# A change to a kernel

A Trainium2 kernel in Tile for eight cores. Each change is traced through the code before it is run; then its result is given, and at the end why.

## The inputs

From the reference program:

~~~python
kernel_name = 'mk_seq_postln_d1_jaxref_r8_e687d2'
_drawn_inputs = setup_float32
def setup_float32(seed: int=0):
    np.random.seed(seed)
    _w = jnp.asarray
    def _L0_attn_setup():
        import jax, jax.numpy as jnp
        import numpy as np
        DIM = 128
        HEADS = 16
        HEAD_DIM = DIM // HEADS
        FEAT = 32
        B, N = (4, 512)
        def _elu1(x):
            return jnp.where(x > 0, x + 1.0, jnp.exp(x))
        key = jax.random.key(0)
        k_x, k_qkv, k_proj, k_wo, k_bo = jax.random.split(key, 5)
        x = jax.random.normal(k_x, (B, N, DIM), dtype=jnp.float32)
        w_qkv = jax.random.normal(k_qkv, (DIM, 3 * DIM), dtype=jnp.float32) * (1.0 / np.sqrt(DIM))
        proj_matrix = jax.random.normal(k_proj, (HEADS, HEAD_DIM, FEAT), dtype=jnp.float32) * (1.0 / np.sqrt(HEAD_DIM))
        w_out = jax.random.normal(k_wo, (DIM, DIM), dtype=jnp.float32) * (1.0 / np.sqrt(DIM))
        b_out = jax.random.normal(k_bo, (DIM,), dtype=jnp.float32) * 0.01
        return {'x': x, 'w_qkv': w_qkv, 'proj_matrix': proj_matrix, 'w_out': w_out, 'b_out': b_out}
    _L0_attn_in = _L0_attn_setup()
    def _L0_ffn_setup():
        import jax, jax.numpy as jnp
        import numpy as np
        B, S, H, F, E = (4, 256, 128, 512, 8)
        key = jax.random.key(0)
        ks = jax.random.split(key, 8)
        s = 1.0 / np.sqrt(H)
        sf = 1.0 / np.sqrt(F)
        return {'x': jax.random.normal(ks[0], (B, S, H), jnp.float32), 'wr': jax.random.uniform(ks[1], (H, E), jnp.float32, -s, s), 'br': jax.random.uniform(ks[2], (E,), jnp.float32, -s, s), 'w1': jax.random.uniform(ks[3], (E, H, F), jnp.float32, -s, s), 'b1': jax.random.uniform(ks[4], (E, F), jnp.float32, -s, s), 'w2': jax.random.uniform(ks[5], (E, F, H), jnp.float32, -sf, sf), 'b2': jax.random.uniform(ks[6], (E, H), jnp.float32, -sf, sf)}
    _L0_ffn_in = _L0_ffn_setup()
    _d = {'L0_attn_x': _L0_attn_in['x'], 'L0_attn_w_qkv': _L0_attn_in['w_qkv'], 'L0_attn_proj_matrix': _L0_attn_in['proj_matrix'], 'L0_attn_w_out': _L0_attn_in['w_out'], 'L0_attn_b_out': _L0_attn_in['b_out'], 'L0_ffn_wr': _L0_ffn_in['wr'], 'L0_ffn_br': _L0_ffn_in['br'], 'L0_ffn_w1': _L0_ffn_in['w1'], 'L0_ffn_b1': _L0_ffn_in['b1'], 'L0_ffn_w2': _L0_ffn_in['w2'], 'L0_ffn_b2': _L0_ffn_in['b2']}
    _x0 = _d['L0_attn_x']
    _d['L0_attn_x'] = jax.random.normal(jax.random.fold_in(jax.random.key(0), 1), (4, 1024, 128), dtype=_x0.dtype)
    del _x0
    return _d
def setup_float32(seed=0):
    import zlib
    import numpy as np
    out = dict(_drawn_inputs(seed))
    spreads = {}
    factors = {'L0_ffn_b1': 3.144}
    for name, (base, spread) in spreads.items():
        noise = np.random.default_rng([zlib.crc32(name.encode()), seed]).standard_normal(out[name].shape)
        drawn = base * np.exp(spread * noise) if base else spread * noise
        out[name] = jnp.asarray(drawn.astype(out[name].dtype))
    for name, factor in factors.items():
        out[name] = (out[name] * factor).astype(out[name].dtype)
    return out
def setup_inputs():
    return {k: jnp.asarray(v).astype(jnp.bfloat16) for k, v in setup_float32(0).items()}
~~~

## The kernel

This version passes the check below.

~~~python
import ml_dtypes
import numpy as np
from concourse import bass, mybir
from concourse.libnrt import (
    TRN2_NUM_CORES_PER_NODE,
    PhysicalAddress,
    get_dma_mask_from_physical,
    logical_to_physical_core_id,
)
NODE = TRN2_NUM_CORES_PER_NODE
BF = mybir.dt.bfloat16
FH = mybir.dt.float16
F32 = mybir.dt.float32
ALU = mybir.AluOpType
ACTF = mybir.ActivationFunctionType
AX = mybir.AxisListType
E, CAP = 8, 64
OFF = 1024.0
EPS_HI = float(np.float32(1e-8).astype(ml_dtypes.bfloat16))
EPS_LO = float(np.float32(1e-8 - EPS_HI).astype(ml_dtypes.bfloat16))
def input_shard_spec():
    return {"L0_attn_x": (("core_a", "core_b"), "hbm", None)}
def _const_c():
    p = np.arange(128)
    m64 = (p[:, None] // 32 == (np.arange(64)[None, :] % 32) // 8).astype(np.float32)
    return m64.astype(ml_dtypes.bfloat16)
def _const_d():
    p = np.arange(128)
    tri = (p[:, None] < p[None, :]).astype(np.float32) - OFF * np.eye(128)
    e64 = (p[:, None] == 0) * np.tile(np.arange(8) * 64.0, 2)[None, :]
    ind4 = np.zeros((128, 512))
    for r in range(4):
        ind4[32 * r : 32 * r + 4] = np.kron(np.eye(4), np.ones((1, 128)))
    return np.concatenate([tri, e64, ind4], 1).astype(ml_dtypes.bfloat16)
def _const_fh():
    iota = np.tile(np.arange(512) - OFF, (128, 1))
    return np.concatenate([iota, np.eye(128)], 1).astype(np.float16)
def _const_f32():
    p = np.arange(128)
    return (np.arange(8)[None, :] * 64.0 + (p % 64)[:, None] - OFF).astype(np.float32)
def kernel(tc, ins, outs):
    nc = tc.nc
    out = outs[0]
    x = ins["L0_attn_x"]
    cc_d = nc.inline_tensor(_const_c(), name="ccd")
    cd_d = nc.inline_tensor(_const_d(), name="cdd")
    cfh_d = nc.inline_tensor(_const_fh(), name="cfhd")
    cf32_d = nc.inline_tensor(_const_f32(), name="cf32d")
    V, S, G, T = nc.vector, nc.scalar, nc.gpsimd, nc.tensor
    PE, ACT, DVE = mybir.EngineType.PE, mybir.EngineType.Activation, mybir.EngineType.DVE
    POOL = mybir.EngineType.Pool
    with tc.sbuf_pool(name="sb", bufs=1) as sb, tc.psum_pool(name="ps", bufs=1) as ps:
        def st(shape, dt, name):
            return sb.tile(shape, dt, name=name)
        def bank(b, shape, name, dt=F32):
            return ps.tile(shape, dt, name=name, tag=f"B{b}", bufs=1)
        kvp = st([128, 4, 64], BF, "kvp")
        kvrx = st([128, 4, 64], BF, "kvrx")
        mine = [st([128, 2, 128], BF, f"mine{g}") for g in range(2)]
        every = [st([128, 8, 2, 128], BF, f"every{g}") for g in range(2)]
        with tc.collective(
            replica_groups=[list(range(8))], shared_outs=[kvrx[:], every[0][:], every[1][:]], sems=3
        ) as cc, tc.manual_schedule(engines={PE, ACT, DVE, POOL}):
            s_kv, *s_out = cc.sems
            x_sb = st([128, 4, 128], BF, "x_sb")
            wqkv = st([128, 384], BF, "wqkv")
            proj = st([128, 32], BF, "proj")
            m64 = st([128, 64], BF, "m64")
            hmask = st([128, 16], BF, "hmask")
            iwr = st([128, 136], BF, "iwr")
            cd = st([128, 656], BF, "cd")
            cen = st([128, 128], BF, "cen")
            cfh = st([128, 640], FH, "cfh")
            pcol = st([128, 8], F32, "pcol")
            wo = st([128, 128], BF, "wo")
            brow = st([128, 2, 136], BF, "brow")
            bcol = st([128, 1], BF, "bcol")
            br_sb = st([128, 8], BF, "br_sb")
            w1 = st([128, 8, 512], BF, "w1")
            w2 = st([128, 8, 4, 128], BF, "w2")
            b1 = st([128, 8, 128], BF, "b1")
            b2b = st([128, 8, 128], BF, "b2b")
            ones = st([128, 128], BF, "ones")
            one0 = st([128, 128], BF, "one0")
            m1 = st([128, 1], F32, "m1")
            one01 = st([128, 128], BF, "one01")
            epsr = st([128, 1], BF, "epsr")
            vaug = st([128, 4, 4, 64], BF, "vaug")
            zer = st([128, 128], BF, "zer")
            ident = iwr[:, 8:136]
            wr = st([128, 8], BF, "wr")
            wrl = st([128, 8], BF, "wrl")
            nc.sync.dma_start(out=x_sb[:], in_=x.rearrange("b (p i) d -> p (b i) d", p=128))
            nc.scalar.dma_start(out=wqkv[:], in_=ins["L0_attn_w_qkv"][:, :])
            nc.sync.dma_start(out=proj[:], in_=ins["L0_attn_proj_matrix"].rearrange("h d f -> (h d) f"))
            nc.scalar.dma_start(out=m64[:], in_=cc_d[:, :])
            S.preload_act_table_set("natural_log_exp_and_others")
            V.memset(one0[:], 0.0)
            V.memset(one0[0:1, :], 1.0)
            V.memset(ones[:], 1.0)
            V.memset(ident, 0.0)
            G.affine_select(
                out=ident, in_=ident, compare_op=ALU.not_equal, fill=1.0, base=0,
                pattern=[[-1, 128]], channel_multiplier=1,
            )
            G.memset(hmask[:], 1.0)
            G.affine_select(
                out=hmask[:], in_=hmask[:], compare_op=ALU.is_ge, fill=0.0, base=0,
                pattern=[[-8, 16]], channel_multiplier=1,
            )
            G.affine_select(
                out=hmask[:], in_=hmask[:], compare_op=ALU.is_ge, fill=0.0, base=7,
                pattern=[[8, 16]], channel_multiplier=-1,
            )
            V.memset(m1[:], -1.0)
            V.memset(vaug[:, :, :, 32:64], 1.0)
            V.memset(zer[:], 0.0)
            V.memset(br_sb[:], 0.0)
            V.memset(brow[:], 0.0)
            V.memset(b1[:], 0.0)
            V.memset(one01[:], 0.0)
            V.memset(one01[0:2, :], 1.0)
            V.memset(epsr[:], EPS_LO)
            V.memset(epsr[0:1, :], EPS_HI)
            nc.sync.dma_start(out=wo[:], in_=ins["L0_attn_w_out"][:, :])
            nc.sync.dma_start(out=wr[:], in_=ins["L0_ffn_wr"][:, :])
            nc.sync.dma_start(out=bcol[:], in_=ins["L0_attn_b_out"].rearrange("(p o) -> p o", o=1))
            nc.sync.dma_start(out=w1[:], in_=ins["L0_ffn_w1"].rearrange("e h f -> h e f"))
            nc.sync.dma_start(
                out=brow[0:1, :, 8:136],
                in_=ins["L0_attn_b_out"].rearrange("(o u p) -> o u p", o=1, u=1).to_broadcast([1, 2, 128]),
            )
            nc.sync.dma_start(out=br_sb[0:1, :], in_=ins["L0_ffn_br"].rearrange("(o p) -> o p", o=1))
            nc.sync.dma_start(out=cd[:], in_=cd_d[:, :])
            nc.sync.dma_start(out=b1[0:4, 0:5, :], in_=ins["L0_ffn_b1"][0:5, :].rearrange("e (k m) -> k e m", k=4))
            tri = cd[:, 0:128]
            e64 = cd[:, 128:144].rearrange("p (j e) -> p j e", j=2)
            ind4 = cd[:, 144:656].rearrange("p (k c) -> p k c", k=4)
            iota = cfh[:, 0:512]
            identh = cfh[:, 512:640]
            def fill(tile_ap, src=ones, stop=False):
                T.matmul(tile_ap, lhsT=one0[:], rhs=src[:].unsqueeze(1).to_broadcast([128, 4, 128]), start=True, stop=stop)
            def q4(t):
                return t[:].rearrange("p (a b) -> p a b", a=4)
            kps = []
            for i in range(4):
                kp = bank(i, [128, 512], f"kp{i}")
                fill(q4(kp), stop=(i == 3))
                kps.append(kp)
            bd = st([128, 512], BF, "bd")
            def mkbd(eng, lo, hi):
                eng.tensor_tensor(
                    bd[:, 32 * lo : 32 * hi].rearrange("p (h f) -> p h f", h=hi - lo),
                    proj[:].unsqueeze(1).to_broadcast([128, hi - lo, 32]),
                    hmask[:, lo:hi].unsqueeze(2).to_broadcast([128, hi - lo, 32]),
                    ALU.mult,
                )
            mkbd(G, 0, 8)
            G.tensor_scalar(cen[:], ident, -1.0 / 128, None, ALU.add)
            xT = st([128, 512], BF, "xT")
            xT_ps = [bank(4, [128, 256], "xT_ps0", BF), bank(7, [128, 256], "xT_ps1", BF)]
            for i in range(4):
                T.transpose(xT_ps[i // 2][:, i % 2 * 128 : i % 2 * 128 + 128], x_sb[:, (0, 2, 1, 3)[i], :], ident)
            V.tensor_copy(xT[:, 0:256], xT_ps[0][:])
            S.copy(xT[:, 256:512], xT_ps[1][:])
            mkbd(V, 8, 16)
            kT = st([128, 512], BF, "kT")
            qT = st([128, 512], BF, "qT")
            kT_ps = [bank(5 + h, [128, 256], f"kT_ps{h}") for h in range(2)]
            T.matmul(kps[3][:, 0:128], lhsT=one0[:], rhs=ones[:], start=True, stop=True)
            for h in range(2):
                c = slice(256 * h, 256 * h + 256)
                T.matmul(kT_ps[h][:], lhsT=wqkv[:, 128:256], rhs=xT[:, c], start=True, stop=True)
            V.tensor_copy(kT[:, 0:256], kT_ps[0][:])
            S.copy(kT[:, 256:512], kT_ps[1][:])
            v_ps = bank(7, [128, 4, 4, 32], "v_ps")
            def vproj(q):
                T.matmul(v_ps[:, q, :, :], lhsT=xT[:, q * 128 : (q + 1) * 128], rhs=wqkv[:, 256:384], start=True, stop=True)
            for q in range(4):
                vproj(q)
            S.copy(vaug[:, :, :, 0:32], v_ps[:])
            qT_ps = bank(4, [128, 512], "qT_ps")
            def kproj(i):
                T.matmul(kps[i][:], lhsT=kT[:, i * 128 : (i + 1) * 128], rhs=bd[:], start=False, stop=True)
            kproj(0)
            T.matmul(qT_ps[:], lhsT=wqkv[:, 0:128], rhs=xT[:], start=True, stop=True)
            V.tensor_copy(qT[:], qT_ps[:])
            kproj(1)
            fill(q4(kps[3]))
            kproj(2)
            kproj(3)
            def ex(pp, nm):
                e_ = st([128, 512], BF, nm + "e")
                S.activation(e_[:], pp[:], ACTF.Exp, bias=m1[:])
                return e_
            def elu(e_, pp, nm):
                r_ = st([128, 512], BF, nm + "r")
                V.scalar_tensor_tensor(r_[:], e_[:], 1.0, pp[:], ALU.min, ALU.max)
                return r_
            wps = bank(6, [128, 2, 128], "woT_ps", BF)
            T.transpose(wps[:, 0, :], wo[:], ident)
            woT = st([128, 128], BF, "woT")
            wrc_ps = bank(7, [128, 8], "wrc_ps")
            T.matmul(wrc_ps[:], lhsT=cen[:], rhs=wr[:], start=True, stop=True)
            kes = [ex(kps[i], f"k{i}") for i in range(4)]
            wrcf = st([128, 8], F32, "wrcf")
            S.copy(wrcf[:], wrc_ps[:])
            G.tensor_copy(iwr[:, 0:8], wrcf[:])
            G.tensor_tensor(wrl[:], wrcf[:], iwr[:, 0:8], ALU.subtract)
            kel = [elu(kes[i], kps[i], f"k{i}") for i in range(4)]
            kv_ps = bank(5, [128, 4, 64], "kv_ps")
            T.matmul(kv_ps[:], lhsT=one0[:], rhs=zer[:].unsqueeze(1).to_broadcast([128, 2, 128]), start=True, stop=False)
            def kvacc(i):
                for g in range(4):
                    T.matmul(
                        kv_ps[:, g, :],
                        lhsT=kel[i][:, g * 128 : (g + 1) * 128],
                        rhs=vaug[:, i, g, :],
                        start=False,
                        stop=(i == 3 and g == 3),
                    )
            qps = []
            def qfill(g, b):
                qps.append(bank(b, [128, 512], f"qp{g}"))
                fill(q4(qps[g]))
            def qproj(g):
                T.matmul(qps[g][:], lhsT=bd[:, g * 128 : (g + 1) * 128], rhs=qT[:], start=False, stop=True)
            qfill(0, 0)
            qproj(0)
            kvacc(0)
            qfill(1, 1)
            kvacc(1)
            qproj(1)
            kvacc(2)
            qfill(2, 7)
            kvacc(3)
            qproj(2)
            qfill(3, 2)
            qproj(3)
            wox = st([128, 136], BF, "wox")
            sbr = st([128, 8], F32, "sbr")
            qes = [ex(qps[0], "q0")]
            S.copy(woT[:], wps[:, 0, :])
            misc_ps = bank(6, [128, 32], "misc_ps")
            T.matmul(misc_ps[:, 0:8], lhsT=woT[:], rhs=iwr[:, 0:8], start=True, stop=False)
            T.matmul(misc_ps[:, 0:8], lhsT=woT[:], rhs=wrl[:], start=False, stop=True)
            T.matmul(misc_ps[:, 16:24], lhsT=one0[:], rhs=br_sb[:], start=True, stop=True)
            T.matmul(misc_ps[0:1, 24:32], lhsT=bcol[:], rhs=iwr[:, 0:8], start=True, stop=False)
            T.matmul(misc_ps[0:1, 24:32], lhsT=bcol[:], rhs=wrl[:], start=False, stop=True)
            qes += [ex(qps[g], f"q{g}") for g in range(1, 4)]
            qel = [elu(qes[0], qps[0], "q0")]
            S.copy(brow[0:1, 0, 0:8], misc_ps[0:1, 24:32])
            S.copy(brow[0:1, 1, 0:8], misc_ps[0:1, 24:32])
            S.copy(wox[:, 0:8], misc_ps[:, 0:8])
            S.copy(sbr[:], misc_ps[:, 16:24])
            V.tensor_tensor(kvp[:], kv_ps[:], m64[:].unsqueeze(1).to_broadcast([128, 4, 64]), ALU.mult)
            nc.scalar.dma_start(out=w2[:], in_=ins["L0_ffn_w2"].rearrange("e (k p) h -> p e k h", k=4))
            nc.scalar.dma_start(out=b2b[:], in_=ins["L0_ffn_b2"][:, :].unsqueeze(0).to_broadcast([128, 8, 128]))
            qel += [elu(qes[g], qps[g], f"q{g}") for g in range(1, 3)]
            q3r = st([128, 512], BF, "q3r")
            for h in range(2):
                c = slice(256 * h, 256 * h + 256)
                V.scalar_tensor_tensor(q3r[:, c], qes[3][:, c], 1.0, qps[3][:, c], ALU.min, ALU.max)
            qel.append(q3r)
            def phys(arm, r):
                return logical_to_physical_core_id(
                    arm.logical % NODE - arm.logical % 8 + r, arm.node_id_4, trn_type="TRN2"
                )
            n_kv = None
            for arm in tc.SwitchCoreId([mybir.EngineType.Pool], n=4 * NODE):
                pd = phys(arm, (arm.logical % 8) ^ 1)
                mask = get_dma_mask_from_physical(arm.pa.phys, pd)
                pa = PhysicalAddress.from_phys(pd)
                cc.remote_dma(
                    kvrx[:], kvp[:], remote_sem=s_kv, pid=pa.pnc, routing_id=arm.pa.rid, dma_engine_mask=mask
                )
                cnt = bin(mask).count("1")
                assert n_kv in (None, cnt)
                n_kv = cnt
            cc.wait_inc(s_kv, n_kv, acquire=[kvrx[:]])
            kvs = st([128, 4, 64], BF, "kvs")
            G.tensor_tensor(kvs[:], kvp[:], kvrx[:], ALU.add)
            nc.sync.dma_start(out=cfh[:], in_=cfh_d[:, :])
            nc.sync.dma_start(out=pcol[:], in_=cf32_d[:, :])
            for r in range(1, 4):
                nc.sync.dma_start(
                    out=b1[32 * r : 32 * r + 4, 4 + r, :], in_=ins["L0_ffn_b1"][4 + r, :].rearrange("(k m) -> k m", k=4)
                )
            nd = [bank(3, [128, 2, 256], "nd0"), bank(4, [128, 2, 256], "nd1")]
            for _ in range(1):
                fill(nd[0][:].rearrange("p a (b c) -> p (a b) c", b=2), ones, stop=True)
            for h in range(2):
                fill(nd[h][:].rearrange("p a (b c) -> p (a b) c", b=2), zer)
                T.matmul(nd[h][:, 0, :], lhsT=one01[:], rhs=epsr[:].to_broadcast([128, 256]), start=False, stop=False)
            G.tensor_copy(wox[:, 8:136], wo[:])
            def ndacc(h):
                for d in range(2):
                    for g in range(4):
                        T.matmul(
                            nd[h][32 * g : 32 * g + 32, d, :],
                            lhsT=kvs[:, g, 32 * (1 - d) : 32 * (1 - d) + 32],
                            rhs=qel[g][:, 256 * h : 256 * h + 256],
                            start=False,
                            stop=(d == 1),
                            tile_position=(0, 32 * g),
                        )
            y_pss = [bank(6, [128, 2, 136], "y_ps0"), bank(5, [128, 2, 136], "y_ps1")]
            def yinit(g):
                T.matmul(y_pss[g][:], lhsT=one0[:], rhs=brow[:], start=True, stop=False)
                for j in range(2):
                    i = 2 * g + j
                    T.matmul(y_pss[g][:, j, :], lhsT=xT[:, i * 128 : i * 128 + 128], rhs=iwr[:], start=False, stop=False)
                    T.matmul(y_pss[g][:, j, 0:8], lhsT=xT[:, i * 128 : i * 128 + 128], rhs=wrl[:], start=False, stop=False)
            for h in range(2):
                ndacc(h)
            yinit(0)
            yinit(1)
            cs = bank(0, [128, 304], "cs")
            cums = [cs[:, 16 * g : 16 * g + 16].rearrange("p (j e) -> p j e", j=2) for g in range(2)]
            cnt = cs[:, 32:48]
            slotB_ps = cs[:, 48:304]
            dmy = bank(7, [128, 512], "dmy")
            for _ in range(2):
                fill(q4(dmy), stop=True)
            z = [st([128, 256], F32, f"z{h}") for h in range(2)]
            aT = st([128, 512], BF, "aT")
            for h in range(2):
                S.activation(z[h][:], nd[h][:, 0, :], ACTF.Ln)
            for h in range(2):
                S.activation(z[h][:], z[h][:], ACTF.Exp, scale=-1.0)
                V.tensor_tensor(aT[:, 256 * h : 256 * h + 256], nd[h][:, 1, :], z[h][:], ALU.mult)
                for j in range(2):
                    i = 2 * h + j
                    T.matmul(y_pss[h][:, j, :], lhsT=aT[:, i * 128 : i * 128 + 128], rhs=wox[:], start=False, stop=(j == 1))
            eps5 = st([128, 1], F32, "eps5")
            V.memset(eps5[:], 1e-5)
            def rsq(o, i):
                S.activation(o, i, ACTF.Abs_reciprocal_sqrt, bias=eps5[:])
            h_pss = {}
            def hinit(e, b, reps=1):
                h_pss[e] = bank(b, [128, 4, 128], f"h_ps{e}")
                for n in range(reps):
                    T.matmul(h_pss[e][:], lhsT=b1[:, e, :], rhs=ind4, start=True, stop=(n < reps - 1))
            def hinit4(es, bs):
                for e, b in zip(es, bs):
                    h_pss[e] = bank(b, [128, 4, 128], f"h_ps{e}")
                for e in es:
                    r = slice(32 * (e - 4), 32 * (e - 4) + 32)
                    T.matmul(
                        h_pss[e][:], lhsT=b1[r, e, :], rhs=ind4[r, :, :], start=True, stop=False,
                        tile_position=(32 * (e - 4), 0),
                    )
            x1 = st([128, 4, 128], BF, "x1")
            oh = st([128, 4, 8], BF, "oh")
            stats = st([128, 4, 6], F32, "stats")
            mv = st([128, 4, 2], F32, "mv")
            rstd = st([128, 4], F32, "rstd")
            nmr = st([128, 4], F32, "nmr")
            slot = st([128, 4], F32, "slot")
            sc = st([128, 4, 8], F32, "sc")
            mx = st([128, 4], F32, "mx")
            P = st([128, 4, 512], BF, "P")
            xg = st([128, 8, 2, 64], BF, "xg")
            slotB = st([128, 256], FH, "slotB")
            slot16 = st([128, 4], FH, "slot16")
            sbrb = sbr[:].unsqueeze(1).to_broadcast([128, 2, 8])
            def gsl(g):
                return slice(2 * g, 2 * g + 2)
            def bn(g):
                for j in range(2):
                    V.bn_stats(stats[:, 2 * g + j, :], y_pss[g][:, j, 8:136])
            def ag(g):
                for j in range(2):
                    V.bn_aggr(mv[:, 2 * g + j, :], stats[:, 2 * g + j, :])
                rsq(rstd[:, gsl(g)], mv[:, gsl(g), 1])
            def r_sc(g, j):
                i = 2 * g + j
                V.scalar_tensor_tensor(sc[:, i, :], y_pss[g][:, j, 0:8], rstd[:, i : i + 1], sbr[:], ALU.mult, ALU.add)
            def r_max(g):
                V.tensor_reduce(mx[:, gsl(g)], sc[:, gsl(g), :], AX.X, ALU.max)
            def r_oh(g):
                sl = gsl(g)
                V.tensor_tensor(oh[:, sl, :], sc[:, sl, :], mx[:, sl].unsqueeze(2).to_broadcast([128, 2, 8]), ALU.is_ge)
                T.matmul(cums[g], lhsT=one0[:], rhs=e64, start=True, stop=False)
                T.matmul(cums[g], lhsT=tri, rhs=oh[:, sl, :], start=False, stop=False)
                T.matmul(cums[g][:, 1, :], lhsT=ones[:], rhs=oh[:, 2 * g, :], start=False, stop=True)
            def r_nmr(g):
                V.scalar_tensor_tensor(nmr[:, gsl(g)], mv[:, gsl(g), 0], -1.0, rstd[:, gsl(g)], ALU.mult, ALU.mult)
            def r_x1(i):
                g, j = divmod(i, 2)
                S.activation(x1[:, i, :], y_pss[g][:, j, 8:136], ACTF.Identity, bias=nmr[:, i : i + 1], scale=rstd[:, i : i + 1])
            def r_slot(g):
                V.tensor_reduce(slot[:, gsl(g)], cums[g], AX.X, ALU.min)
                G.tensor_copy(slot16[:, gsl(g)], slot[:, gsl(g)])
            def mkP(i, c=slice(0, 512)):
                V.tensor_scalar(P[:, i, c], iota[:, c], slot[:, i : i + 1], None, ALU.is_equal)
            S.preload_act_table_set("abs_reciprocal_sqrt_and_small")
            hinit(0, 3, 5)
            hinit(2, 4)
            bn(0)
            ag(0)
            bn(1)
            ag(1)
            r_nmr(0)
            r_sc(0, 0)
            r_sc(0, 1)
            r_nmr(1)
            r_max(0)
            r_sc(1, 0)
            r_oh(0)
            r_sc(1, 1)
            hinit(3, 1)
            for i in range(4):
                r_x1(i)
            S.preload_act_table_set("gelu_and_others")
            r_max(1)
            r_slot(0)
            r_oh(1)
            mkP(0)
            r_slot(1)
            mkP(1)
            hinit(1, 6)
            lo, hi = slice(0, 256), slice(256, 512)
            xg0 = bank(7, [128, 512], "xg0")
            T.matmul(xg0[:], lhsT=x1[:, 0, :], rhs=P[:, 0, :], start=True, stop=False)
            for c in (lo, hi):
                for i in (2, 3):
                    mkP(i, c)
            T.matmul(xg0[:], lhsT=x1[:, 1, :], rhs=P[:, 1, :], start=False, stop=True)
            for e, n in ((0, 2), (2, 6)):
                S.copy(xg[:, e : e + n, 0, :], xg0[:, 64 * e : 64 * (e + n)].rearrange("p (e c) -> p e c", e=n))
            xg1 = bank(2, [128, 512], "xg1")
            def xgm(c, e0, parts):
                for j in range(2):
                    T.matmul(xg1[:, c], lhsT=x1[:, 2 + j, :], rhs=P[:, 2 + j, c], start=(j == 0), stop=(j == 1))
                for n in parts:
                    V.tensor_copy(xg[:, e0 : e0 + n, 1, :], xg1[:, 64 * e0 : 64 * (e0 + n)].rearrange("p (e c) -> p e c", e=n))
                    e0 += n
            def mkslotB():
                for i in range(4):
                    g, j = divmod(i, 2)
                    T.matmul(
                        slotB_ps[64 * g : 64 * g + 64, j * 128 : j * 128 + 128],
                        lhsT=slot16[:, i : i + 1].to_broadcast([128, 64]), rhs=identh, start=True, stop=True,
                    )
                for j in range(2):
                    T.matmul(
                        cnt.rearrange("p (g e) -> p g e", g=2),
                        lhsT=ones[:], rhs=oh[:, j : 4 : 2, :], start=(j == 0), stop=(j == 1),
                    )
            xgm(lo, 0, (1, 3))
            mkslotB()
            pT = st([128, 8, 256], BF, "pT")
            y_sb = st([128, 8, 128], BF, "y_sb")
            ges, fps = {}, {}
            def H(e):
                ges[e] = sb.tile([128, 4, 128], BF, name=f"ge{e}", tag="ge", bufs=8)
                for k in range(4):
                    T.matmul(
                        h_pss[e][:, k, :], lhsT=w1[:, e, k * 128 : k * 128 + 128], rhs=xg[:, e, :, :],
                        start=False, stop=(k == 3),
                    )
                S.activation(ges[e][:], h_pss[e][:], ACTF.Gelu)
            def finit(es, b):
                f = bank(b, [128, len(es), 128], f"f_ps{es[0]}")
                for n, e in enumerate(es):
                    fps[e] = (f, n, es)
            def Fm(e):
                f, n, es = fps[e]
                for k in range(4):
                    T.matmul(f[:, n, :], lhsT=ges[e][:, k, :], rhs=w2[:, e, k, :], start=(k == 0), stop=(k == 3))
                if e == es[-1]:
                    V.tensor_tensor(y_sb[:, es[0] : e + 1, :], f[:], b2b[:, es[0] : e + 1, :], ALU.add)
            def mkpT(es):
                for e in es:
                    V.tensor_scalar(pT[:, e, :], slotB[:], pcol[:, e : e + 1], None, ALU.is_equal)
            o_pss = {}
            def oinit(i, b):
                o_pss[i] = bank(b, [128, 128], f"o_ps{i}")
                T.matmul(o_pss[i][:], lhsT=ident, rhs=x1[:, i, :], start=True, stop=False)
            def U(j):
                for e in range(8):
                    for g in range(2):
                        r = slice(64 * g, 64 * g + 64)
                        T.matmul(
                            o_pss[2 * g + j][:],
                            lhsT=pT[r, e, j * 128 : j * 128 + 128],
                            rhs=y_sb[r, e, :],
                            start=False,
                            stop=(e == 7),
                        )
            H(0)
            V.tensor_copy(slotB[:], slotB_ps)
            xgm(hi, 4, (4,))
            H(1)
            cmax = st([1, 1], F32, "cmax")
            over = st([1, 1], mybir.dt.int32, "over")
            V.tensor_reduce(cmax[:], cnt[0:1, :], AX.X, ALU.max)
            mkpT([0, 1, 2, 3])
            V.tensor_scalar(over[:], cmax[:], float(CAP), None, ALU.is_gt)
            H(2)
            H(3)
            hinit4((4, 5, 6, 7), (5, 7, 2, 0))
            H(4)
            finit([0, 1], 3)
            Fm(0)
            H(5)
            Fm(1)
            H(6)
            mkpT([4, 5])
            finit([2, 3], 6)
            Fm(2)
            H(7)
            S.preload_act_table_set("abs_reciprocal_sqrt_and_small")
            Fm(3)
            mkpT([6, 7])
            finit([4, 5], 4)
            Fm(4)
            Fm(5)
            oinit(0, 3)
            oinit(2, 6)
            finit([6], 1)
            Fm(6)
            finit([7], 5)
            Fm(7)
            U(0)
            oinit(1, 7)
            oinit(3, 2)
            U(1)
            over_r = nc.values_load(over[0:1, 0:1], engines=[PE, ACT, DVE], min_val=0, max_val=1)
            with tc.If(over_r > 0):
                ohf = st([128, 4, 8], F32, "ohf")
                seen = st([128, 4], F32, "seen")
                V.memset(seen[:], 0.0)
                for e in range(8):
                    V.tensor_tensor(ohf[:, :, e], oh[:, :, e], seen[:], ALU.is_gt)
                    V.tensor_tensor(seen[:], oh[:, :, e], seen[:], ALU.max)
                x1T = st([128, 512], BF, "x1T")
                x1T_ps = bank(5, [128, 512], "x1T_ps", BF)
                for i in range(4):
                    T.transpose(x1T_ps[:, i * 128 : (i + 1) * 128], x1[:, i, :], ident)
                V.tensor_copy(x1T[:], x1T_ps[:])
                acc = st([128, 4, 128], F32, "acc")
                tmp = st([128, 4, 128], F32, "tmp")
                V.tensor_copy(acc[:], x1[:])
                gd = st([128, 4, 512], BF, "gd")
                for e in range(8):
                    for k in range(4):
                        hd = bank(4 if k % 2 else 1, [128, 4, 128], f"hd{e}_{k}")
                        T.matmul(hd[:], lhsT=b1[:, e, :], rhs=ind4[:, k : k + 1, :].to_broadcast([128, 4, 128]), start=True, stop=False)
                        T.matmul(hd[:], lhsT=w1[:, e, k * 128 : k * 128 + 128], rhs=x1T[:].rearrange("p (a b) -> p a b", a=4), start=False, stop=True)
                        S.activation(gd[:, k, :].rearrange("p (a b) -> p a b", a=4), hd[:], ACTF.Gelu)
                    fd = bank(5, [128, 4, 128], f"fd{e}")
                    for i in range(4):
                        for k in range(4):
                            T.matmul(fd[:, i, :], lhsT=gd[:, k, i * 128 : i * 128 + 128], rhs=w2[:, e, k, :], start=(k == 0), stop=(k == 3))
                    V.tensor_tensor(tmp[:], fd[:], b2b[:, e : e + 1, :].to_broadcast([128, 4, 128]), ALU.add)
                    for i in range(4):
                        V.scalar_tensor_tensor(acc[:, i, :], tmp[:, i, :], ohf[:, i, e : e + 1], acc[:, i, :], ALU.mult, ALU.add)
                for i in range(4):
                    V.tensor_copy(o_pss[i][:], acc[:, i, :])
                S.preload_act_table_set("abs_reciprocal_sqrt_and_small")
            st2 = st([128, 4, 6], F32, "st2")
            mv2 = st([128, 4, 2], F32, "mv2")
            rstd2 = st([128, 4], F32, "rstd2")
            nmr2 = st([128, 4], F32, "nmr2")
            def l2stats(t):
                for i in t:
                    V.bn_stats(st2[:, i, :], o_pss[i][:])
                for i in t:
                    V.bn_aggr(mv2[:, i, :], st2[:, i, :])
                sl = slice(t[0], t[1] + 1, t[1] - t[0])
                rsq(rstd2[:, sl], mv2[:, sl, 1])
            def l2apply(t):
                a, b = t
                V.scalar_tensor_tensor(nmr2[:, b : b + 1], mv2[:, b, 0:1], -1.0, rstd2[:, b : b + 1], ALU.mult, ALU.mult)
                V.tensor_scalar(mine[a % 2][:, a // 2, :], o_pss[a][:], mv2[:, a, 0:1], rstd2[:, a : a + 1], ALU.subtract, ALU.mult)
                S.activation(mine[b % 2][:, b // 2, :], o_pss[b][:], ACTF.Identity, bias=nmr2[:, b : b + 1], scale=rstd2[:, b : b + 1])
            l2stats((0, 2))
            for i in (1, 3):
                V.bn_stats(st2[:, i, :], o_pss[i][:])
            l2apply((0, 2))
            for i in (1, 3):
                V.bn_aggr(mv2[:, i, :], st2[:, i, :])
            rsq(rstd2[:, 1:4:2], mv2[:, 1:4:2, 1])
            l2apply((1, 3))
            ov = out.rearrange("b (h p i) d -> p (b h) i d", h=2, p=128)
            for arm in tc.SwitchCoreId([mybir.EngineType.Pool, mybir.EngineType.SP], n=4 * NODE):
                r = arm.logical % 8
                ps_ = arm.pa.phys
                pd = phys(arm, 0)
                if r:
                    pa = PhysicalAddress.from_phys(pd)
                    for g in range(2):
                        cc.remote_dma(
                            every[g][:, r, :, :], mine[g][:], remote_sem=s_out[g], pid=pa.pnc,
                            routing_id=arm.pa.rid, dma_engine_mask=get_dma_mask_from_physical(ps_, pd),
                        )
                else:
                    tot = sum(bin(get_dma_mask_from_physical(phys(arm, q), ps_)).count("1") for q in range(1, 8))
                    for g in range(2):
                        nc.sync.dma_start(out=ov[:, 0, 2 * g : 2 * g + 2, :], in_=mine[g][:])
                    for g in range(2):
                        cc.wait_inc(s_out[g], tot, acquire=[every[g][:]])
                        nc.sync.dma_start(out=ov[:, 1:8, 2 * g : 2 * g + 2, :], in_=every[g][:, 1:8, :, :])
~~~

## The check

Each version is built for the chip and then run in the instruction-level simulator with its race detector on. The run must end, and the outputs must be finite and agree with the reference within bounds. A version can fail by a data race, a semaphore race, a deadlock, NaN or inf, wrong values, a read of memory that it has not written, or a refusal by the build. The simulator fills memory that was never written with NaN and refuses most reads of bytes that still belong to an earlier tile. Tile gives a tile its slot at its first write; tiles of one tag take their slots in the order in which the code first writes them, while other ready work may be reordered; a deadlock over slots is found when the kernel is built. The race detector takes semaphore waits and drains, with what follows from them, as order. Queue order serves between TensorE's matmuls and transposes, except in the row-tile case below; on another engine it does not order a compute instruction's write after an earlier compute instruction's read, whatever the distance. It also counts as data races, when nothing orders them, two engines on one PSUM bank and 32-partition quadrant, reads included; two matmuls from different row tiles of one tiling mode into one bank and quadrant; and two Pool instructions in which different Q7 cores both read or both write the same 16 partitions, the cores being counted from each operand's start partition. A wait on an engine's compute instruction covers its earlier compute instructions. Most reads of SBUF or PSUM bytes last written under another tensor's name are refused, padding included.

## Change 1, to the kernel above

~~~diff
--- before.py
+++ after.py
@@ -429,13 +429,14 @@
             T.matmul(xg0[:], lhsT=x1[:, 1, :], rhs=P[:, 1, :], start=False, stop=True)
             for e, n in ((0, 2), (2, 6)):
                 S.copy(xg[:, e : e + n, 0, :], xg0[:, 64 * e : 64 * (e + n)].rearrange("p (e c) -> p e c", e=n))
-            xg1 = bank(2, [128, 512], "xg1")
-            def xgm(c, e0, parts):
+            def xgm(c, b, e0, parts):
+                xg1 = bank(b, [128, 256], f"xg1{b}")
                 for j in range(2):
-                    T.matmul(xg1[:, c], lhsT=x1[:, 2 + j, :], rhs=P[:, 2 + j, c], start=(j == 0), stop=(j == 1))
+                    T.matmul(xg1[:], lhsT=x1[:, 2 + j, :], rhs=P[:, 2 + j, c], start=(j == 0), stop=(j == 1))
+                o = 0
                 for n in parts:
-                    V.tensor_copy(xg[:, e0 : e0 + n, 1, :], xg1[:, 64 * e0 : 64 * (e0 + n)].rearrange("p (e c) -> p e c", e=n))
-                    e0 += n
+                    V.tensor_copy(xg[:, e0 + o : e0 + o + n, 1, :], xg1[:, 64 * o : 64 * (o + n)].rearrange("p (e c) -> p e c", e=n))
+                    o += n
             def mkslotB():
                 for i in range(4):
                     g, j = divmod(i, 2)
@@ -448,8 +449,10 @@
                         cnt.rearrange("p (g e) -> p g e", g=2),
                         lhsT=ones[:], rhs=oh[:, j : 4 : 2, :], start=(j == 0), stop=(j == 1),
                     )
-            xgm(lo, 0, (1, 3))
+            xgm(lo, 2, 0, (1, 3))
             mkslotB()
+            V.tensor_copy(slotB[:], slotB_ps)
+            xgm(hi, 5, 4, (4,))
             pT = st([128, 8, 256], BF, "pT")
             y_sb = st([128, 8, 128], BF, "y_sb")
             ges, fps = {}, {}
@@ -490,8 +493,6 @@
                             stop=(e == 7),
                         )
             H(0)
-            V.tensor_copy(slotB[:], slotB_ps)
-            xgm(hi, 4, (4,))
             H(1)
             cmax = st([1, 1], F32, "cmax")
             over = st([1, 1], mybir.dt.int32, "over")
@@ -524,8 +525,13 @@
             finit([7], 5)
             Fm(7)
             U(0)
-            oinit(1, 7)
-            oinit(3, 2)
+            for i, b in ((1, 7), (3, 2)):
+                o_pss[i] = bank(b, [128, 128], f"o_ps{i}")
+            for n in range(2):
+                for i in (1, 3):
+                    g = n ^ (i // 2)
+                    r = slice(64 * g, 64 * g + 64)
+                    T.matmul(o_pss[i][:], lhsT=ident[r, :], rhs=x1[r, i, :], start=(n == 0), stop=False)
             U(1)
             over_r = nc.values_load(over[0:1, 0:1], engines=[PE, ACT, DVE], min_val=0, max_val=1)
             with tc.If(over_r > 0):
@@ -577,9 +583,9 @@
                 V.tensor_scalar(mine[a % 2][:, a // 2, :], o_pss[a][:], mv2[:, a, 0:1], rstd2[:, a : a + 1], ALU.subtract, ALU.mult)
                 S.activation(mine[b % 2][:, b // 2, :], o_pss[b][:], ACTF.Identity, bias=nmr2[:, b : b + 1], scale=rstd2[:, b : b + 1])
             l2stats((0, 2))
-            for i in (1, 3):
-                V.bn_stats(st2[:, i, :], o_pss[i][:])
+            V.bn_stats(st2[:, 1, :], o_pss[1][:])
             l2apply((0, 2))
+            V.bn_stats(st2[:, 3, :], o_pss[3][:])
             for i in (1, 3):
                 V.bn_aggr(mv2[:, i, :], st2[:, i, :])
             rsq(rstd2[:, 1:4:2], mv2[:, 1:4:2, 1])
~~~

### Trace

1. The diff, hunk by hunk.
 - `xgm` takes a bank `b` and allocates its own `[128, 256]` tile: tags B2 ("xg12") and B5 ("xg15"), replacing one `[128, 512]` tile in B2. The offset `o` is local.
 - `xgm(lo, 2, 0, (1, 3))`, `mkslotB()`, the slotB copy and `xgm(hi, 5, 4, (4,))` now all stand before `H(0)`.
 - The slotB copy and the old hi call leave the place after `H(0)`.
 - `oinit(1, 7)` and `oinit(3, 2)` become a loop of four 64-row matmuls into B7 and B2.
 - `V.bn_stats` of tile 3 moves after `l2apply((0, 2))`.

2. New offsets of `xgm`. The lo call has e0=0 and parts (1, 3). Trip 1 has o=0, n=1: it reads `xg1[:, 0:64]` and writes `xg[:, 0:1, 1, :]`. Trip 2 has o=1, n=3: it reads `xg1[:, 64:256]` and writes `xg[:, 1:4, 1, :]`. The hi call has e0=4, n=4: it reads columns 0:256 and writes `xg[:, 4:8, 1, :]`. Each tile's 256 fp32 columns are written by two matmuls with start at j=0 and accumulation at j=1, and `P[:, 2 + j, c]` has 256 columns. Shapes agree, and every column read was written under that tile's own name.

3. Is B5 free for "xg15"? First writes under B5 run kT_ps0, kv_ps, y_ps1, xg15, h_ps4, f_ps7, then x1T_ps and fd0 to fd7 inside the If. The readers of y_ps1 are `bn(1)`, the `r_sc(1, ...)` pair, and `r_x1(2)` and `r_x1(3)` on ScalarE. All stand in the code before xg15. The hi matmuls need x1 tiles 2 and 3 anyway, which come from those last activations. The next owner, h_ps4, is first written in `hinit4`, after `H(3)`, and waits for the DVE copy out of xg15. No instruction in that chain waits on a later one, so no slot cycle appears.

4. Is B2 still sound? xg12 follows kT/kps/qp users, the last being qp3, read by ACT and DVE long before. h_ps6 then follows in `hinit4`, then o_ps3. xg12's two copies on DVE precede h_ps6's first write in program order. This closes too.

5. The moved slotB copy. `mkslotB` writes `slotB_ps`, that is `cs[:, 48:304]`, and `cnt`, both in bank 0, on TensorE. The DVE copy comes after the last of these in the code, so Tile adds the wait. The later reader of bank 0, the cmax reduce, is on the same engine as the copy. h_ps7 takes bank 0 afterwards, after both reads. `mkpT` reads slotB after the copy. Nothing is left unwritten.

6. DVE and PE order around `H(0)`. DVE now does the lo copies, the slotB copy and the hi copy; PE does lo, `mkslotB`, hi, then `H(0)`. `H(0)` reads `xg[:, 0, :, :]`, from the ScalarE copy and the first lo copy. The hi matmuls need `P[:, 2:4, hi]`, produced by `mkP` earlier on DVE. Each wait points backward.

7. The o_ps loop, by hand. For n=0, i=1: i // 2 = 0, g=0, r = 0:64, `start=True`, bank 7. For n=0, i=3: i // 2 = 1, g=1, r = 64:128, `start=True`, bank 2. For n=1, i=1: g=1, r = 64:128, `start=False`, bank 7. For n=1, i=3: g=0, r = 0:64, `start=False`, bank 2. Arithmetically, identity rows 0:64 and 64:128 against the matching x1 rows sum to x1 over the 128 output partitions: the n=0 matmul already covers all partitions, writing zeros in half of them, and n=1 adds the other half. The values would be right if the writes were ordered.

8. Are the two writes into one bank ordered? The operands start at partitions 0 and 64 with 64 rows each, so they sit in the row tiles at 0 and 64 of one tiling mode. In bank 7, the matmul from rows 0:64 is followed by one from rows 64:128, both covering all four quadrants. The Trainium skill's PSUM page states that different row tiles may not access one bank at the same time, that software must synchronise them, and that such writes raise the collision error or give silently wrong sums. The check says queue order serves between TensorE's matmuls and transposes, "except in the row-tile case below".

9. Could some other wait separate them? Between the two bank 7 matmuls stands only the bank 2 matmul from rows 64:128. The third matmul shares its row tile with the second, not with the first, so its queue order behind the second, with no wait, says nothing about the first. Its inputs are `ident` and `x1`, settled long before, so no fresh wait on DVE or ACT that could follow from the first matmul is needed. Tile gives two TensorE instructions that write one tile queue order only, so no semaphore arises from the shared bank. Bank 2 has the mirror case: rows 64:128, then rows 0:64. Nothing in the printed lines closes this.

10. How does the original avoid it? `oinit` used all 128 rows, one full-array matmul, and `U` writes `o_pss[2 * g + j]` only from `r = slice(64 * g, 64 * g + 64)`: o_ps1 only from rows 0:64, o_ps3 only from rows 64:128. Each bank thus saw a single 64-row tile. After the change, `U(1)` also meets the exposure: its first write to bank 7 comes from rows 0:64, after the n=1 write from rows 64:128, and bank 2 likewise the other way round.

11. The final norm. `V.bn_stats(st2[:, 1, :], o_pss[1][:])` stays ahead of `l2apply((0, 2))`; tile 3 follows it. Both `bn_aggr` calls come after both statistics. During the move ScalarE reads o_ps2 in bank 6 while DVE reads bank 3 or bank 2, so no bank is shared. This part closes.

12. Weighing. The `xgm` split, the slotB move and the norm reorder hold. The identity matmuls place two row tiles of one mode into bank 7, and likewise into bank 2, with no wait between them. That is present on every schedule, because the engine order is fixed and no semaphore is generated. The values and shapes would otherwise be right, so the forecast is a data race on a PSUM bank.

Verdict before the run: it fails with a data race (chance of passing: 5 in 100).

### Result

The version failed with a data race.

~~~text
concourse.bass_interp.WorkerRaceCondition: Worker process crashed during simulation: 1 (exit code 1), 2 (exit code 1), 3 (exit code 1), 4 (exit code 1), 5 (exit code 1), 6 (exit code 1), 7 (exit code 1), 8 (exit code 1)
Worker 1 raised bass_rust.PsumBankConflict: PSUM bank conflict (core 0): PE WRITE(o_ps1_1100) and the earlier PE WRITE(o_ps1_1100) both use PSUM bank 5, partitions 0-31, and nothing orders them: the earlier instruction is PE instruction #406 and engine PE is only synchronized with PE instructions through #372. PSUM collision: two Tensor Engine matmuls from different row tiles (stationary operands at SBUF partitions 0 and 64, tiling mode 64x128) write the same PSUM bank quadrant (partitions 0-127 and 0-127) without ordering. The PE array runs different row tiles of one tiling mode concurrently; [cut]
Prior Instruction I-1102 :  PE Matmult out=[dt.float32@o_ps1_1100_set:[[128, 128], [1, 128]]] in=[dt.bfloat16@x1_879_set+128:[[512, 64], [1, 128]], dt.bfloat16@iwr_116_set+8:[[136, 64], [1, 128]]] start_tensor_calc=True stop_tensor_calc=False tile_size=(64, 128) tile_position=(0, 0) ldweights=False  layer=timed_kernel
Current Instruction I-1104 :  PE Matmult out=[dt.float32@o_ps1_1100_set:[[128, 128], [1, 128]]] in=[dt.bfloat16@x1_879_set+32896:[[512, 64], [1, 128]], dt.bfloat16@iwr_116_set+8712:[[136, 64], [1, 128]]] start_tensor_calc=False stop_tensor_calc=False tile_size=(64, 128) tile_position=(64, 0) ldweights=False  layer=timed_kernel
Prior Instruction Traceback:
File "kernel.py", line 534, in kernel
T.matmul(o_pss[i][:], lhsT=ident[r, :], rhs=x1[r, i, :], start=(n == 0), stop=False)
~~~

## Trying a fix

Step 8 found it: for `o_ps1`, I-1102 (earlier, PE #406) uses rows at 0 and I-1104 at 64, while PE is synchronized only through #372. Bank 5 is tag B7; the message is cut. `o_ps3` repeats it. Each initialization needs one 128-row matmul.

~~~diff
--- before.py
+++ after.py
@@ -526,11 +526,6 @@
             Fm(7)
             U(0)
-            for i, b in ((1, 7), (3, 2)):
-                o_pss[i] = bank(b, [128, 128], f"o_ps{i}")
-            for n in range(2):
-                for i in (1, 3):
-                    g = n ^ (i // 2)
-                    r = slice(64 * g, 64 * g + 64)
-                    T.matmul(o_pss[i][:], lhsT=ident[r, :], rhs=x1[r, i, :], start=(n == 0), stop=False)
+            oinit(1, 7)
+            oinit(3, 2)
             U(1)
             over_r = nc.values_load(over[0:1, 0:1], engines=[PE, ACT, DVE], min_val=0, max_val=1)
~~~

`oinit` sums all 128 rows in one matmul, and `U(1)` then adds to each bank from a single 64-row tile, so neither B7 nor B2 mixes row tiles of one mode. The split `xgm`, the earlier slotB copy and the moved statistics remain. Their unrun tail could still hide a bank fault, but B5 and B2 have backward waits only, and in `l2apply` ScalarE and VectorE use different output banks. Chance of passing: 93 in 100.

The patched version passed the check.

The run confirms, in the simulator and not on a chip, that one 128-row matmul per tile removes the race from `o_ps1` and `o_ps3`. The patch cures the fault and gives up only the split identity matmuls. "Each initialization needs one 128-row matmul" is too strong: a real wait between the two half-height matmuls would order them too, though `U(1)`'s first write to each bank, from the other row tile than the second half, would then need a wait as well. The remaining hunks passed together; none was tested alone. The printed code shows no other place to mend.

## Why change 1 failed

The deciding rule, in the check and in the Trainium skill's PSUM page, is that different row tiles of one tiling mode may not write one bank and quadrant together and that software must order them; queue order does not. Before the change one full-height matmul per tile, followed by `U` from one 64-row tile, kept to it.

A chip would be exposed too: the skill page measured error 1004 for such writes at four or more fp32 columns per matmul, and these have 128. This kernel on a chip: not run.

The trace in hindsight. The forecast before the first run was right. Step 8 decided it, with step 9 ruling out an intervening wait. Step 11 holds by tag. But the message places `o_ps1`, tagged B7, in PSUM bank 5. Steps 7 to 10 and 12, where they say "bank 7", name the tag, not the physical bank: false as a bank number, 5 being right for `o_ps1`. The finding is untouched, since distinct tags keep distinct banks. Step 4 is false in naming kT among the users of B2: `kT_ps0` and `kT_ps1` are under B5 and B6, and before "xg12" B2 held only `kp2` and `qp3`; its conclusion does not turn on that. The patched version keeps the `xgm` split, the slotB move and the norm reorder, and its pass bears out the conclusions of steps 2 to 6 and 11 for the simulator, for these hunks together.

To carry over. When a full-height matmul is split into half-height ones, check whether two matmuls from different row tiles of one tiling mode, be it the two halves or a half and a later matmul, write one PSUM bank and quadrant with only TensorE queue order between them.
